# A change to a kernel

A Trainium2 kernel in raw Bass. Each change is traced through the code before it is run; then its result is given, and at the end why.

## The inputs

From the reference program:

~~~python
kernel_name = 'mk_adj_resnorm_d1_adj_r2_04494c'
_drawn_inputs = setup_inputs
def setup_inputs(seed: int=0):
    np.random.seed(seed)
    _w = jnp.asarray
    def _rec_inputs():
        import jax
        import jax.numpy as jnp
        _gk = jax.random.key(seed)
        x = -0.001003 + 1 * jax.random.normal(jax.random.fold_in(_gk, 1), (4096, 128), jnp.float32)
        _a = jax.random.bernoulli(jax.random.fold_in(_gk, 2), 0.00390625, (4096, 4096))
        adj = _a.astype(jnp.int32)
        return (x, adj)
    x, adj = _rec_inputs()
    def _L0_gnn_setup():
        import jax, jax.numpy as jnp
        import numpy as np
        IN_FEATURES = 128
        OUT_FEATURES = 128
        N_HEADS = 4
        N_HIDDEN = OUT_FEATURES // N_HEADS
        N_NODES = 3072
        SLOPE = 0.01
        MASK_VAL = -9000000000000000.0
        key = jax.random.key(seed)
        k1, k2, k3, k4 = jax.random.split(key, 4)
        h = jax.random.normal(k1, (N_NODES, IN_FEATURES), dtype=jnp.float32)
        adj_mat = jax.random.randint(k2, (N_NODES, N_NODES), 0, 2, dtype=jnp.int32)
        W = jax.random.normal(k3, (IN_FEATURES, N_HIDDEN * N_HEADS), dtype=jnp.float32) * (1.414 * np.sqrt(2.0 / (IN_FEATURES + N_HIDDEN * N_HEADS)))
        a = jax.random.normal(k4, (N_HEADS, 2 * N_HIDDEN, 1), dtype=jnp.float32) * (1.414 * np.sqrt(2.0 / (2 * N_HIDDEN + 1)))
        return {'h': h, 'adj_mat': adj_mat, 'W': W, 'a': a}
    _L0_gnn_all = _L0_gnn_setup()
    _L0_gnn_in = {k: v for k, v in _L0_gnn_all.items() if k in ('W', 'a')}
    del _L0_gnn_all
    return {'x': x, 'adj': adj, 'L0_gnn_W': _L0_gnn_in['W'], 'L0_gnn_a': _L0_gnn_in['a']}
def setup_inputs(seed=0):
    import zlib
    import numpy as np
    out = dict(_drawn_inputs(seed))
    spreads = {}
    factors = {}
    for name, (base, spread) in spreads.items():
        noise = np.random.default_rng([zlib.crc32(name.encode()), seed]).standard_normal(out[name].shape)
        drawn = base * np.exp(spread * noise) if base else spread * noise
        out[name] = jnp.asarray(drawn.astype(out[name].dtype))
    for name, factor in factors.items():
        out[name] = (out[name] * factor).astype(out[name].dtype)
    return out
~~~

## The kernel

This version passes the check below. Lines that stand in the diff are not repeated here, as marked.

~~~python
import concourse.bass as bass
from concourse import mybir
from contextlib import ExitStack
def graph_attention_residual_norm(
    nc: bass.Bass,
    x: bass.AP,
    adj: bass.AP,
    W: bass.AP,
    a: bass.AP,
    score_rows: bass.AP,
    out: bass.AP,
):
    fp32 = mybir.dt.float32
    bf16 = mybir.dt.bfloat16
    fp8 = mybir.dt.float8e4
    i32 = mybir.dt.int32
    u32 = mybir.dt.uint32
    u8 = mybir.dt.uint8
    ALU = mybir.AluOpType
    ACT = mybir.ActivationFunctionType
    AX = mybir.AxisListType
    N, F = x.shape
    H = a.shape[0]
    D = F // H
    K = D + 1
# ... lines 26 to 41 stand in the diff
    BANK = 512
    NB_ACC = NT // PER
    READS = NB_ACC // 2
    DVE_TILES = (1,)
    BY_MATMUL = (0, 1)
    ACT_STORES = tuple(range(0, STEPS, 2))
    CONVERT_SPAN = GROUPS - 8
    DVE_STORE_LAG, ACT_STORE_LAG = 4, 6
    JOIN_AT = 2
    FINISH_AT = (4, 6)
    X_AT = 10
    S4_AFTER = 8
    CONVERT_FIRST = 5
    BIG = float(2 ** 60)
    TINY = float(2.0 ** -100)
# ... lines 57 to 63 stand in the diff
    LATE_STORES = {0: (12, 13), 1: (14,), 2: (15,)}
    def dve_tiles(g):
        return DVE_TILES[g % len(DVE_TILES)]
    def j_by_matmul(g):
        return bool(BY_MATMUL[g % len(BY_MATMUL)])
    def act_stores(k):
        return k < STEPS or k % STEPS in ACT_STORES
    def stores_before(k, by_act):
        return sum(act_stores(i) == by_act for i in range(k))
    act_before = [0]
    dve_before = [0]
# ... lines 75 to 81 stand in the diff
        return ((s % H) * NB_ACC + j) % ACC
    def reads_before(s, j):
        had = [(s0, j0) for s0 in range(s) for j0 in range(NB_ACC) if bank_of(s0, j0) == bank_of(s, j)]
        return had[-1][0] * READS + had[-1][1] // 2 + 1 if had else None
    ctx = ExitStack()
    with ctx:
        def sb(name, shape, dt):
            return ctx.enter_context(nc.sbuf_tensor(name, shape, dt))
        def pb(name, shape, dt):
            return ctx.enter_context(nc.psum_tensor(name, shape, dt))
        def sem(name):
# ... lines 93 to 101 stand in the diff
        heads = sb("heads", [P, NT, H, K], fp32)
        joined = sb("joined", [P, NT, 2, K], fp32)
        y = sb("y", [P, NT, F], fp32)
        rden = sb("rden", [P, NT, H], fp32)
        stats = sb("stats", [P, NT, 6], fp32)
        moments = sb("moments", [P, NT, 2], fp32)
# ... lines 108 to 113 stand in the diff
        avec = sb("avec", [P, H, 2, D], fp32)
        wprod = sb("wprod", [P, H, 2, D], fp32)
        wa = sb("wa", [P, 2, H], fp32)
        wx = sb("wx", [P, H, K], fp32)
        xsum = sb("xsum", [P, XSUMS], fp32)
        sT = sb("sT", [P, N // P, H], fp32)
        t = sb("t", [P, T, H], fp32)
        tneg = sb("tneg", [P, T, H], fp32)
        tbig = sb("tbig", [P, T, H], fp32)
        eA = sb("eA", [P, T, H], fp32)
        eB = sb("eB", [P, T, H], fp32)
        ab = sb("ab", [P, N // P, H, 2], fp32)
        tmax = sb("tmax", [P, H], fp32)
        tcol = sb("tcol", [H, 1], fp32)
# ... lines 128 to 154 stand in the diff
        srow_in = [sem(f"srow_in{i}") for i in range(2)]
        s4_out, y_out = sem("s4_out"), sem("y_out")
        ident_ready, consts_ready = sem("ident_ready"), sem("consts_ready")
        pool_chain = sem("pool_chain")
        dve_chain = sem("dve_chain")
        wx_ready = sem("wx_ready")
        start_filled = sem("start_filled")
        start_read_act = sem("start_read_act")
        start_read_dve = sem("start_read_dve")
# ... lines 164 to 171 stand in the diff
        act_above, dve_above = sem("act_above"), sem("dve_above")
        i_ready, j_ready = sem("i_ready"), sem("j_ready")
        group_summed = sem("group_summed")
# ... lines 175 to 180 stand in the diff
            else:
                eng.wait_ge(start_read_act, u + 1 - sum(v < u for v in VECTOR_READS))
        def was_stored(eng, k):
            eng.wait_ge(stored_act if act_stores(k) else stored_dve, stores_before(k + 1, act_stores(k)))
        block = ctx.enter_context(nc.Block())
        x_tiles = x.rearrange("(b q r) f -> q b (r f)", q=P, r=R)
        x_rows = x.rearrange("(c j p) f -> c p j f", p=P, j=NT)
        out_rows = out.rearrange("(c j p) f -> c p j f", p=P, j=NT)
        @block.sync
        def _(sp):
            sp.dma_start(xq.rearrange("p b r f -> p b (r f)"), x_tiles).then_inc(x_in, 16)
            sp.dma_start(wraw[:, :], W).then_inc(w_in, 16)
            sp.dma_start(avec[:, :, :, :].rearrange("p h k d -> p (h k d)"),
                         a.rearrange("h e o -> (h e o)").partition_broadcast(P)).then_inc(a_in, 16)
            def load_adj(k):
                if k >= 2:
                    sp.wait_ge(rows_converted, k - 1)
                n, half = k // 2, k % 2
                sp.dma_start(adj_rows[:, k % 2, :],
                             adj[n * P:(n + 1) * P, half * HALF:(half + 1) * HALF]).then_inc(adj_in[k % 2], 16)
# ... lines 201 to 208 stand in the diff
                load_adj(k)
            start_was_read(sp, U_ST - 1)
            sp.dma_start(score_rows, s4).then_inc(s4_out, 16)
            load_adj(S4_AFTER)
            sp.wait_ge(s4_out, 16)
            load_srow(0)
            load_srow(1)
            sp.dma_start(y[:, :, :], x_rows[0]).then_inc(y_in, 16)
# ... lines 217 to 224 stand in the diff
                    if CONVERT_AT[i] == gc and k < NCH * STEPS:
                        load_adj(k)
                if gc == X_AT and c:
                    sp.wait_ge(y_normed, c)
                    sp.dma_start(out_rows[c - 1], y[:, :, :]).then_inc(y_out, 16)
                    sp.wait_ge(y_out, 16 * c)
                    sp.dma_start(y[:, :, :], x_rows[c]).then_inc(y_in, 16)
            sp.wait_ge(y_normed, NCH)
            sp.dma_start(out_rows[NCH - 1], y[:, :, :]).then_inc(y_out, 16)
            sp.wait_ge(y_out, 16 * NCH)
        @block.gpsimd
        def _(pool):
            made = [0]
            def link(ins):
                made[0] += 1
                ins.then_inc(pool_chain, 1)
                pool.wait_ge(pool_chain, made[0])
# ... lines 242 to 267 stand in the diff
                pool.tensor_tensor(rstd[:, :], rstd[:, :], power[:, :], ALU.pow).then_inc(rstd_ready, 1)
        @block.scalar
# ... lines 270 to 287 stand in the diff
                    store_edges(p // 4)
                    store_edges(p // 4 + 1)
# ... lines 290 to 318 stand in the diff
                    if STORE_AT[i] == gc and act_stores(STEPS + i):
                        store_edges((c + 1) * STEPS + i)
        @block.vector
        def _(dve):
            made = [0]
            def link(ins):
                made[0] += 1
                ins.then_inc(dve_chain, 1)
                dve.wait_ge(dve_chain, made[0])
            def convert(k):
                dve.wait_ge(adj_in[k % 2], 16 * (k // 2 + 1))
                if k >= 2:
                    dve.wait_ge(words_turned, k - 1)
                nc.vector.tensor_scalar(edge_rows[:, k % 2, :], adj_rows[:, k % 2, :], 0.0, EDGE,
# ... lines 333 to 346 stand in the diff
            w3 = wraw[:, :].rearrange("p (h d) -> p h d", h=H)
            link(nc.vector.tensor_tensor(wprod[:, :, :, :], w3.unsqueeze(2).broadcast_to([P, H, 2, D]),
                                         avec[:, :, :, :], ALU.mult))
            link(nc.vector.tensor_reduce(wa[:, :, :].rearrange("p k h -> p h k"), wprod[:, :, :, :], AX.X, ALU.add))
            nc.vector.tensor_copy(wx[:, :, 0:D], w3)
            nc.vector.tensor_copy(wx[:, :, D:K], wa[:, 1, :].unsqueeze(2)).then_inc(wx_ready, 1)
            for k in range(CONVERT_FIRST):
                convert(k)
            start_was_read(dve, U_MEAN - 1)
            link(nc.vector.tensor_copy(t[:, :, :], h1[:, :, :, D]))
            nc.vector.tensor_reduce(tmax[:, :], t[:, :, :].rearrange("p t h -> p h t"), AX.X,
                                    ALU.max).then_inc(tmax_ready, 1)
            nc.vector.memset(h1[:, :, :, D], 1.0)
            dve.wait_ge(consts_ready, 1)
            dve.wait_ge(start_filled, U_MEAN + 1)
# ... lines 362 to 369 stand in the diff
                                    ALU.mult).then_inc(tdiag_ready, 1)
# ... lines 371 to 376 stand in the diff
            dve.wait_ge(start_read_dve, len(VECTOR_READS))
            for to in (eA, eB):
# ... lines 379 to 418 stand in the diff
                    dve.wait_ge(stored_act, stores_before(STEPS * (c + 1), True))
                    if c and stores_before(STEPS * (c + 1), False):
                        dve.wait_ge(stored_dve, stores_before(STEPS * (c + 1), False))
                if g == 0:
                    dve.wait_ge(a_split, H)
                    dve.wait_ge(b_split, H)
                if g >= ISLOTS:
                    dve.wait_ge(group_summed, g - ISLOTS + 1)
                nc.vector.scalar_tensor_tensor(imat[:, g % ISLOTS, :].bitcast(u32),
                                               above[:, g % CSLOTS, :].bitcast(u32), I_SHIFT,
# ... lines 429 to 435 stand in the diff
                    dve.wait_ge(group_summed, j_groups[n - JSLOTS] + 1)
                nc.vector.tensor_tensor(jmat[:, n % JSLOTS, :].bitcast(u32), imat[:, g % ISLOTS, :].bitcast(u32),
# ... lines 438 to 444 stand in the diff
                    nc.vector.tensor_reduce(joined[:, i * NT // READS:(i + 1) * NT // READS, :, :], view, AX.X,
                                            ALU.add).then_inc(sums_read, 1)
                dve.wait_ge(sums_read, (s + 1) * READS)
                if s == 0:
                    dve.wait_ge(exp_done, 3)
                rows = ab[:, c * NT:(c + 1) * NT, h, :]
                link(nc.vector.tensor_tensor(joined[:, :, :, :], joined[:, :, :, :],
                                             rows.unsqueeze(3).broadcast_to([P, NT, 2, K]), ALU.mult))
                link(nc.vector.tensor_tensor(heads[:, :, h, :], joined[:, :, 0, :], joined[:, :, 1, :], ALU.add))
            def finish(c, part):
                if part == 0:
                    link(nc.vector.reciprocal(rden[:, :, :], heads[:, :, :, D]))
                    link(nc.vector.tensor_tensor(heads[:, :, :, 0:D], heads[:, :, :, 0:D],
                                                 rden[:, :, :].unsqueeze(3).broadcast_to([P, NT, H, D]), ALU.mult))
                    dve.wait_ge(y_in, 16 * (c + 1))
                    y4 = y[:, :, :].rearrange("p j (h d) -> p j h d", h=H)
                    link(nc.vector.tensor_tensor(y4, y4, heads[:, :, :, 0:D], ALU.add))
                    for j in range(NT):
                        last = nc.vector.bn_stats(stats[:, j, :], y[:, j, :])
                    link(last)
                    for j in range(NT):
                        last = nc.vector.bn_aggr(moments[:, j, :], stats[:, j, :])
                    last.then_inc(moments_ready, 1)
                else:
                    dve.wait_ge(rstd_ready, c + 1)
                    for j in range(NT):
                        last = nc.vector.tensor_scalar(y[:, j, :], y[:, j, :], moments[:, j, 0:1], rstd[:, j:j + 1],
                                                       ALU.subtract, ALU.mult)
# ... lines 473 to 479 stand in the diff
                for i in range(STEPS if c + 1 < NCH else 0):
                    if STORE_AT[i] == gc and not act_stores(STEPS + i):
                        store_edges((c + 1) * STEPS + i)
                    if CONVERT_AT[i] == gc:
                        convert((c + 1) * STEPS + i)
                if b == JOIN_AT and s:
                    join(s - 1)
                if not j_by_matmul(g):
                    make_j(g)
                if c and gc in FINISH_AT:
                    finish(c - 1, FINISH_AT.index(gc))
            join(NCH * H - 1)
            finish(NCH - 1, 0)
            finish(NCH - 1, 1)
        @block.tensor
        def _(pe):
            def turn_words(k):
                pe.wait_ge(rows_converted, k + 1)
                if k >= 2:
# ... lines 499 to 506 stand in the diff
                    start_was_read(pe, u - ACC)
# ... lines 508 to 528 stand in the diff
            nc.tensor.matmul(free_bank(U_MEAN)[0:XSUMS, 0:H * K], xsum[:, :],
                             wx[:, :, :].rearrange("p h k -> p (h k)"), start=True, stop=True).then_inc(start_filled, 1)
# ... lines 531 to 558 stand in the diff
                if not j_by_matmul(g):
                    pe.wait_ge(j_ready, j_before[g + 1])
                for j in range(NT):
                    bank = bank_of(s, j // PER)
                    if b == 0 and j % PER == 0:
                        had = reads_before(s, j // PER)
                        if had:
                            pe.wait_ge(sums_read, had)
                        nc.tensor.matmul(acc[:, bank, :, :], ones[:, :],
# ... lines 568 to 576 stand in the diff
                                             skip_group_check=True)
                            j_m = edges[:, c % 2, b, cols].bitcast(fp8)
                        else:
                            nc.tensor.matmul(to[:, 0:KP], i_m, weights[:, k, h, 0:KP], start=False, stop=False,
# ... lines 581 to 587 stand in the diff
    import concourse.bacc as bacc
    from concourse.bass_utils import run_bass_kernel_spmd
    nc = bacc.Bacc("TRN2", target_bir_lowering=False, num_devices=1)
    arrays = {"x": x, "adj": adj, "W": L0_gnn_W, "a": L0_gnn_a}
    arrays = {name: np.ascontiguousarray(value) for name, value in arrays.items()}
    args = [nc.dram_tensor(name, v.shape, mybir.dt.from_np(v.dtype), kind="ExternalInput").ap()
            for name, v in arrays.items()]
    heads = arrays["a"].shape[0]
    rows, features = arrays["x"].shape
    score_rows = nc.dram_tensor("score_rows", (heads, rows), mybir.dt.float32, kind="Internal").ap()
    out = nc.dram_tensor("out", (rows, features), mybir.dt.float32, kind="ExternalOutput").ap()
    graph_attention_residual_norm(nc, *args, score_rows, out)
    r = run_bass_kernel_spmd(nc, [arrays], core_ids=[0])
    return r.results[0]["out"]
~~~

## The check

Each version is built for the chip and then run in the instruction-level simulator with its race detector on. The run must end, and the outputs must be finite and agree with the reference within bounds. A version can fail by a data race, a semaphore race, a deadlock, NaN or inf, wrong values, a read of memory that it has not written, or a refusal by the build. The simulator fills memory that was never written with NaN and refuses most reads of bytes that still belong to an earlier tile.

## Change 1, to the kernel above

~~~diff
--- before.py
+++ after.py
@@ -26,16 +26,19 @@
     PARTS = 3
     KP = PARTS * K
     P = 128
-    R = 4
+    R = 2
     B = N // (P * R)
     T = B * R
+    GT = 4
+    GB = GT // R
+    G = T // GT
     CH = 1024
     NCH = N // CH
     NT = CH // P
     HB = B // 2
     HALF = N // 2
     STEPS = 2 * NT
-    GROUPS = H * B
+    GROUPS = H * G
     ALLG = NCH * GROUPS
     ACC = 6
     PER = 2
@@ -57,7 +60,7 @@
     EPS = 1e-5
     CSLOTS, ISLOTS, JSLOTS = 4, 3, 3
     EDGE, I_SHIFT = -0.125, 5
-    XSUMS = B
+    XSUMS = N // BANK
     CONVERT_AT = [i * CONVERT_SPAN // (STEPS - 1) for i in range(STEPS)]
     TURN_AT = [at + 1 for at in CONVERT_AT]
     STORE_AT = [at + (ACT_STORE_LAG if i in ACT_STORES else DVE_STORE_LAG) for i, at in enumerate(CONVERT_AT)]
@@ -75,7 +78,7 @@
     j_groups = [g for g in range(ALLG) if not j_by_matmul(g)]
     j_before = [0]
     for g in range(ALLG):
-        act_before.append(act_before[-1] + R - dve_tiles(g))
+        act_before.append(act_before[-1] + GT - dve_tiles(g))
         dve_before.append(dve_before[-1] + dve_tiles(g))
         j_before.append(j_before[-1] + (not j_by_matmul(g)))
     def bank_of(s, j):
@@ -93,9 +96,9 @@
             return ctx.enter_context(nc.semaphore(name))
         adj_rows = sb("adj_rows", [P, 2, HALF], i32)
         edge_rows = sb("edge_rows", [P, 2, HALF], fp8)
-        edges = sb("edges", [P, 2, B, CH * R], u8)
-        above = sb("above", [P, CSLOTS, CH * R], u8)
-        ij = sb("ij", [P, ISLOTS + JSLOTS, CH * R], u8)
+        edges = sb("edges", [P, 2, G, GB * CH * R], u8)
+        above = sb("above", [P, CSLOTS, GB * CH * R], u8)
+        ij = sb("ij", [P, ISLOTS + JSLOTS, GB * CH * R], u8)
         imat, jmat = ij[:, 0:ISLOTS, :], ij[:, ISLOTS:, :]
         weights = sb("weights", [P, T + 1, H, 2 * KP], bf16)
         srow = sb("srow", [P, 2, CH], fp32)
@@ -108,6 +111,7 @@
         rstd = sb("rstd", [P, NT], fp32)
         power = sb("power", [P, NT], fp32)
         ident = sb("ident", [P, P], fp32)
+        ident16 = sb("ident16", [P, P], bf16)
         ones = sb("ones", [P, P], bf16)
         onesf = sb("onesf", [H, P], fp32)
         wraw = sb("wraw", [P, F], fp32)
@@ -128,27 +132,40 @@
         tdiag = sb("tdiag", [H, H], fp32)
         tall = sb("tall", [P, H], fp32)
         meanw = sb("meanw", [P, H, K], fp32)
-        split_a = sb("split_a", [P, T + 1, K], fp32)
+        split = sb("split", [P, T * K], fp32)
         ij32 = ij[:, :, :].rearrange("p s c -> p (s c)").bitcast(fp32)
         h1 = ij32[:, 0:T * H * K].rearrange("p (t h k) -> p t h k", t=T, h=H)
-        split_b = ij32[:, T * H * K:T * H * K + (T + 1) * K].rearrange("p (t k) -> p t k", k=K)
-        early = edges[:, 1, :, :].rearrange("p b c -> p (b c)").bitcast(fp32)
+        late_above = above[:, CSLOTS - 3:, :].rearrange("p s c -> p (s c)").bitcast(fp32)[:, 0:2 * T * K].rearrange(
+            "p (z c) -> p z c", z=2)
+        def split_a(h):
+            return late_above[:, h % 2, :].rearrange("p (t k) -> p t k", k=K)
+        def split_b(h):
+            at = (split[:, :], ij32[:, T * H * K:T * H * K + T * K])[h % 2]
+            return at.rearrange("p (t k) -> p t k", k=K)
+        def part_of(h, side, part):
+            return weights[:, 0:T, h, side * KP + part * K:side * KP + (part + 1) * K]
+        early = edges[:, 1, :, :].rearrange("p g c -> p (g c)").bitcast(fp32)
         xq = early[:, 0:T * F].rearrange("p (b r f) -> p b r f", b=B, r=R)
         xT = early[:, T * F:2 * T * F]
         s4 = early[0:H, 0:N]
         acc_all = pb("acc_all", [P, ACC, PER, BANK // PER], fp32)
         acc = acc_all[:, :, :, 0:2 * KP]
-        tr = [pb(f"tr{i}", [P, BANK], fp32) for i in range(2)]
+        tr = [pb(f"tr{i}", [P, 2 * BANK], bf16) for i in range(2)]
+        def columns(i, j):
+            first = (i // R) * CH * R + i % R
+            if j is None:
+                return slice(first, first + CH * R - R + 1, R)
+            return slice(first + j * P * R, first + (j + 1) * P * R - R + 1, R)
         def start_bank(u):
             return acc_all[:, u % ACC, :, :].rearrange("p j c -> p (j c)")
         U_XT = 0
-        U_PROJ = U_XT + B
+        U_PROJ = U_XT + N // BANK
         U_MEAN = U_PROJ + T // 2
         U_TMAX = U_MEAN + 1
-        U_S4 = U_TMAX + 1
+        U_TALL = U_TMAX + 1
+        U_S4 = U_TALL + 1
         U_ST = U_S4 + N // BANK
-        U_TALL = U_ST + 1
-        U_ALL = U_TALL + 1
+        U_ALL = U_ST + 1
         VECTOR_READS = (U_MEAN, U_TMAX, U_TALL)
         x_in, w_in, a_in, y_in = sem("x_in"), sem("w_in"), sem("a_in"), sem("y_in")
         adj_in = [sem(f"adj_in{i}") for i in range(2)]
@@ -164,8 +181,13 @@
         tmax_ready, tdiag_ready = sem("tmax_ready"), sem("tdiag_ready")
         t_ready = sem("t_ready")
         exp_in, exp_done = sem("exp_in"), sem("exp_done")
-        mean_ready = sem("mean_ready")
+        a_residual1, a_residual2 = sem("a_residual1"), sem("a_residual2")
+        b_product = sem("b_product")
+        b_residual1, b_residual2 = sem("b_residual1"), sem("b_residual2")
+        b_high = sem("b_high")
+        a_middle, b_middle = sem("a_middle"), sem("b_middle")
         a_split, b_split = sem("a_split"), sem("b_split")
+        mean_split = sem("mean_split")
         rows_converted = sem("rows_converted")
         words_turned = sem("words_turned")
         stored_act, stored_dve = sem("stored_act"), sem("stored_dve")
@@ -175,6 +197,10 @@
         sums_read = sem("sums_read")
         rden_ready, added = sem("rden_ready"), sem("added")
         moments_ready, rstd_ready, y_normed = sem("moments_ready"), sem("rstd_ready"), sem("y_normed")
+        def store_place(k):
+            c, n, half = k // STEPS, k // 2 % NT, k % 2
+            blocks = edges[:, c % 2, :, :].rearrange("p g (b x) -> p (g b) x", b=GB)
+            return blocks[:, half * HB:(half + 1) * HB, n * P * R:(n + 1) * P * R]
         def start_was_read(eng, u):
             if u in VECTOR_READS:
                 eng.wait_ge(start_read_dve, sum(v <= u for v in VECTOR_READS))
@@ -201,8 +227,8 @@
             def load_srow(s):
                 c, h = s // H, s % H
                 if s >= 2:
-                    sp.wait_ge(act_above, act_before[(s - 1) * B])
-                    sp.wait_ge(dve_above, dve_before[(s - 1) * B])
+                    sp.wait_ge(act_above, act_before[(s - 1) * G])
+                    sp.wait_ge(dve_above, dve_before[(s - 1) * G])
                 sp.dma_start(srow[:, s % 2, :],
                              score_rows[h, c * CH:(c + 1) * CH].partition_broadcast(P)).then_inc(srow_in[s % 2], 16)
             for k in range(S4_AFTER):
@@ -217,8 +243,8 @@
             for k in range(S4_AFTER + 1, STEPS + 2):
                 load_adj(k)
             for g in range(ALLG):
-                c, gc, s = g // GROUPS, g % GROUPS, g // B
-                if g % B == 0 and s >= 1 and s + 1 < NCH * H:
+                c, gc, s = g // GROUPS, g % GROUPS, g // G
+                if g % G == 0 and s >= 1 and s + 1 < NCH * H:
                     load_srow(s + 1)
                 for i in range(STEPS):
                     k = (c + 1) * STEPS + i + 2
@@ -242,26 +268,25 @@
             link(pool.memset(ident[:, :], 0.0))
             pool.affine_select(out=ident[:, :], in_=ident[:, :], compare_op=ALU.not_equal, fill=1.0,
                                base=0, pattern=[[-1, P]], channel_multiplier=1).then_inc(ident_ready, 1)
+            pool.wait_ge(ident_ready, 1)
+            link(pool.tensor_copy(ident16[:, :], ident[:, :]))
             link(pool.memset(ones[:, :], 1.0))
             link(pool.memset(power[:, :], -0.5))
             link(pool.memset(meanw[:, :, :], 0.0))
             pool.memset(onesf[:, :], 1.0).then_inc(consts_ready, 1)
             pool.wait_ge(exp_done, 2)
             link(pool.tensor_scalar(eB[:, :, :], eB[:, :, :], -1.0, 0.0, ALU.mult, ALU.add))
-            for h in range(H):
-                w = weights[:, :, h, KP:2 * KP].rearrange("p t (c k) -> p t c k", k=K)
-                if h:
-                    pool.wait_ge(b_split, h)
-                link(pool.tensor_tensor(split_b[:, 0:T, :], h1[:, :, h, :],
-                                        eB[:, :, h:h + 1].broadcast_to([P, T, K]), ALU.mult))
-                if h == 0:
-                    pool.wait_ge(mean_ready, 1)
-                link(pool.tensor_copy(split_b[:, T, :], meanw[:, h, :]))
-                link(pool.tensor_copy(w[:, :, 0, :], split_b))
-                link(pool.tensor_tensor(split_b, split_b, w[:, :, 0, :], ALU.subtract))
-                link(pool.tensor_copy(w[:, :, 1, :], split_b))
-                link(pool.tensor_tensor(split_b, split_b, w[:, :, 1, :], ALU.subtract))
-                pool.tensor_copy(w[:, :, 2, :], split_b).then_inc(b_split, 1)
+            for pair in range(0, H, 2):
+                for h in (pair, pair + 1):
+                    if h >= 2:
+                        pool.wait_ge(b_split, h - 1)
+                    pool.tensor_tensor(split_b(h), h1[:, :, h, :],
+                                       eB[:, :, h:h + 1].broadcast_to([P, T, K]), ALU.mult).then_inc(b_product, 1)
+                for part in range(2):
+                    for h in (pair, pair + 1):
+                        pool.wait_ge((b_high, b_middle)[part], h + 1)
+                        pool.tensor_tensor(split_b(h), split_b(h), part_of(h, 1, part),
+                                           ALU.subtract).then_inc((b_residual1, b_residual2)[part], 1)
             for c in range(NCH):
                 pool.wait_ge(moments_ready, c + 1)
                 link(pool.tensor_scalar(rstd[:, :], moments[:, :, 1], 1.0, EPS, ALU.mult, ALU.add))
@@ -270,18 +295,18 @@
         def _(act):
             def store_edges(k):
                 act.wait_ge(words_turned, k + 1)
-                c, n, half = k // STEPS, k // 2 % NT, k % 2
+                c = k // STEPS
                 if k == STEPS + min(ACT_STORES, default=0):
                     act.wait_ge(start_filled, U_ALL)
                     act.wait_ge(s4_out, 16)
                 if c >= 2:
                     act.wait_ge(group_summed, (c - 1) * GROUPS)
-                to = edges[:, c % 2, half * HB:(half + 1) * HB, n * P * R:(n + 1) * P * R].bitcast(fp32)
-                act.copy(to, tr[k % 2][:, :].rearrange("p (b n) -> p b n", b=HB)).then_inc(stored_act, 1)
-            for k in range(B):
+                act.copy(store_place(k).bitcast(fp32), tr[k % 2][:, :].bitcast(fp32).rearrange("p (b n) -> p b n", b=HB)
+                         ).then_inc(stored_act, 1)
+            for k in range(N // BANK):
                 act.wait_ge(start_filled, U_XT + k + 1)
-                nc.scalar.activation(xT[:, k * BANK:(k + 1) * BANK].rearrange("f (q r) -> f r q", r=R),
-                                     start_bank(U_XT + k).rearrange("f (r q) -> f r q", r=R), ACT.Identity,
+                nc.scalar.activation(xT[:, k * BANK:(k + 1) * BANK].rearrange("f (b q r) -> f b r q", b=GB, r=R),
+                                     start_bank(U_XT + k).rearrange("f (b r q) -> f b r q", b=GB, r=R), ACT.Identity,
                                      accum_out=xsum[:, k:k + 1]).then_inc(start_read_act, 1)
             for p in range(T // 2):
                 if p % 8 == 0:
@@ -290,29 +315,46 @@
                 act.wait_ge(start_filled, U_PROJ + p + 1)
                 act.copy(h1[:, 2 * p:2 * p + 2, :, :].rearrange("p t h k -> p (t h k)"),
                          start_bank(U_PROJ + p)[:, 0:2 * H * K]).then_inc(start_read_act, 1)
+            act.wait_ge(exp_in, 1)
+            nc.scalar.activation(eA[:, :, :], eA[:, :, :], ACT.Exp).then_inc(exp_done, 1)
+            nc.scalar.activation(eB[:, :, :], eB[:, :, :], ACT.Exp, scale=0.01).then_inc(exp_done, 1)
             for k in range(N // BANK):
                 act.wait_ge(start_filled, U_S4 + k + 1)
                 act.copy(s4[:, k * BANK:(k + 1) * BANK], start_bank(U_S4 + k)[0:H, :]).then_inc(start_read_act, 1)
+                if k % 4 == 3:
+                    store_edges(4 + k // 2 - 1)
+                    store_edges(4 + k // 2)
             act.wait_ge(start_filled, U_ST + 1)
             act.copy(sT[:, :, :].rearrange("p i h -> p (i h)"),
                      start_bank(U_ST)[:, 0:(N // P) * H]).then_inc(start_read_act, 1)
-            act.wait_ge(exp_in, 1)
-            nc.scalar.activation(eA[:, :, :], eA[:, :, :], ACT.Exp).then_inc(exp_done, 1)
-            nc.scalar.activation(eB[:, :, :], eB[:, :, :], ACT.Exp, scale=0.01).then_inc(exp_done, 1)
-            act.wait_ge(exp_in, 2)
-            nc.scalar.activation(ab[:, :, :, :], ab[:, :, :, :], ACT.Exp).then_inc(exp_done, 1)
-            for k in range(4, min(LATE_STORES[0])):
+            early_stores = list(range(8, min(LATE_STORES[0])))
+            for pair in range(0, H, 2):
+                for part in range(PARTS):
+                    for h in (pair, pair + 1):
+                        if part:
+                            act.wait_ge((a_residual1, a_residual2)[part - 1], h + 1)
+                            act.copy(part_of(h, 0, part), split_a(h)).then_inc((a_middle, a_split)[part - 1], 1)
+                        act.wait_ge((b_product, b_residual1, b_residual2)[part], h + 1)
+                        act.copy(part_of(h, 1, part), split_b(h)).then_inc((b_high, b_middle, b_split)[part], 1)
+                    if early_stores and part == 1:
+                        store_edges(early_stores.pop(0))
+                if pair == 0:
+                    act.wait_ge(exp_in, 2)
+                    nc.scalar.activation(ab[:, :, :, :], ab[:, :, :, :], ACT.Exp).then_inc(exp_done, 1)
+            for k in early_stores:
                 store_edges(k)
             act.wait_ge(t_ready, 1)
             for g in range(ALLG):
-                c, gc, h, b, s = g // GROUPS, g % GROUPS, g // B % H, g % B, g // B
+                c, gc, h, b, s = g // GROUPS, g % GROUPS, g // G % H, g % G, g // G
                 if b == 0:
                     act.wait_ge(srow_in[s % 2], 16 * (s // 2 + 1))
+                if g == 1:
+                    act.wait_ge(a_split, H)
                 if g >= CSLOTS:
                     act.wait_ge(i_ready, g - CSLOTS + 1)
-                for r in range(R - dve_tiles(g)):
-                    nc.scalar.activation(above[:, g % CSLOTS, r:CH * R:R], srow[:, s % 2, :], ACT.Sigmoid,
-                                         bias=tbig[:, b * R + r, h:h + 1], scale=BIG).then_inc(act_above, 1)
+                for i in range(GT - dve_tiles(g)):
+                    nc.scalar.activation(above[:, g % CSLOTS, columns(i, None)], srow[:, s % 2, :], ACT.Sigmoid,
+                                         bias=tbig[:, b * GT + i, h:h + 1], scale=BIG).then_inc(act_above, 1)
                 for k in LATE_STORES.get(g, ()):
                     store_edges(k)
                 for i in range(STEPS if c + 1 < NCH else 0):
@@ -333,14 +375,13 @@
                                         ALU.is_gt, ALU.mult, saturate=False).then_inc(rows_converted, 1)
             def store_edges(k):
                 dve.wait_ge(words_turned, k + 1)
-                c, n, half = k // STEPS, k // 2 % NT, k % 2
+                c = k // STEPS
                 if c == 1:
                     dve.wait_ge(start_filled, U_ALL)
                     dve.wait_ge(s4_out, 16)
                 if c >= 2:
                     dve.wait_ge(group_summed, (c - 1) * GROUPS)
-                to = edges[:, c % 2, half * HB:(half + 1) * HB, n * P * R:(n + 1) * P * R].bitcast(u32)
-                nc.vector.tensor_copy(to, tr[k % 2][:, :].bitcast(u32).rearrange("p (b n) -> p b n", b=HB)
+                nc.vector.tensor_copy(store_place(k).bitcast(u32), tr[k % 2][:, :].bitcast(u32).rearrange("p (b n) -> p b n", b=HB)
                                       ).then_inc(stored_dve, 1)
             dve.wait_ge(w_in, 16)
             dve.wait_ge(a_in, 16)
@@ -362,8 +403,7 @@
             link(nc.vector.tensor_scalar(meanw[0:XSUMS, :, :].rearrange("p h k -> p (h k)"),
                                          start_bank(U_MEAN)[0:XSUMS, 0:H * K], TINY, None,
                                          ALU.mult))
-            nc.vector.memset(meanw[0:XSUMS, :, D], TINY * (N // XSUMS)).then_inc(mean_ready, 1)
-            dve.wait_ge(mean_ready, 1)
+            link(nc.vector.memset(meanw[0:XSUMS, :, D], TINY * (N // XSUMS)))
             dve.wait_ge(start_filled, U_TMAX + 1)
             link(nc.vector.tensor_reduce(tcol[:, :], start_bank(U_TMAX)[0:H, 0:P], AX.X, ALU.max))
             nc.vector.tensor_scalar(tdiag[:, :], ident[0:H, 0:H], tcol[:, :], None,
@@ -371,6 +411,12 @@
             dve.sem_inc(start_read_dve, 2)
             nc.vector.tensor_scalar(tneg[:, :, :], t[:, :, :], -1.0, None, ALU.mult)
             nc.vector.tensor_scalar(tbig[:, :, :], t[:, :, :], BIG, None, ALU.mult).then_inc(t_ready, 1)
+            both = weights[:, T, :, :].rearrange("p h (z c k) -> p h z c k", z=2, k=K)
+            for part in range(PARTS):
+                link(nc.vector.tensor_copy(both[:, :, :, part, :], meanw[:, :, :].unsqueeze(2).broadcast_to([P, H, 2, K])))
+                if part < PARTS - 1:
+                    link(nc.vector.tensor_tensor(meanw[:, :, :], meanw[:, :, :], both[:, :, 0, part, :], ALU.subtract))
+            nc.vector.sem_inc(mean_split, 1)
             convert(CONVERT_FIRST)
             dve.wait_ge(start_filled, U_TALL + 1)
             nc.vector.tensor_copy(tall[:, :], start_bank(U_TALL)[:, 0:H]).then_inc(start_read_dve, 1)
@@ -379,40 +425,48 @@
                 last = nc.vector.tensor_tensor(to[:, :, :], t[:, :, :],
                                                tall[:, :].unsqueeze(1).broadcast_to([P, T, H]), ALU.subtract)
             last.then_inc(exp_in, 1)
-            start_was_read(dve, U_ST)
-            link(nc.vector.tensor_tensor(sT[:, :, :], sT[:, :, :],
-                                         tall[:, :].unsqueeze(1).broadcast_to([P, N // P, H]), ALU.add))
-            nc.vector.tensor_scalar(ab[:, :, :, 0], sT[:, :, :], 0.99, 0.0, ALU.mult, ALU.min)
-            nc.vector.tensor_scalar(ab[:, :, :, 1], sT[:, :, :], -0.99, 0.0, ALU.mult,
-                                    ALU.min).then_inc(exp_in, 1)
             def compare(g):
-                h, b, s = g // B % H, g % B, g // B
+                h, b, s = g // G % H, g % G, g // G
                 n = dve_tiles(g)
                 if n and b < 2:
                     dve.wait_ge(srow_in[s % 2], 16 * (s // 2 + 1))
+                if n and g == 1:
+                    dve.wait_ge(a_split, H)
                 if n and g >= CSLOTS:
                     dve.wait_ge(i_ready, g - CSLOTS + 1)
-                for r in range(R - n, R):
-                    nc.vector.tensor_scalar(above[:, g % CSLOTS, r:CH * R:R], srow[:, s % 2, :],
-                                            tneg[:, b * R + r, h:h + 1], None, ALU.is_ge).then_inc(dve_above, 1)
+                for i in range(GT - n, GT):
+                    nc.vector.tensor_scalar(above[:, g % CSLOTS, columns(i, None)], srow[:, s % 2, :],
+                                            tneg[:, b * GT + i, h:h + 1], None, ALU.is_ge).then_inc(dve_above, 1)
             dve.wait_ge(exp_done, 1)
-            for h in range(H):
-                w = weights[:, :, h, 0:KP].rearrange("p t (c k) -> p t c k", k=K)
-                if h:
-                    dve.wait_ge(a_split, h)
-                nc.vector.tensor_tensor(split_a[:, 0:T, :], h1[:, :, h, :],
-                                        eA[:, :, h:h + 1].broadcast_to([P, T, K]), ALU.mult)
-                link(nc.vector.tensor_copy(split_a[:, T, :], meanw[:, h, :]))
-                link(nc.vector.tensor_copy(w[:, :, 0, :], split_a[:, :, :]))
-                link(nc.vector.tensor_tensor(split_a[:, :, :], split_a[:, :, :], w[:, :, 0, :], ALU.subtract))
-                link(nc.vector.tensor_copy(w[:, :, 1, :], split_a[:, :, :]))
-                link(nc.vector.tensor_tensor(split_a[:, :, :], split_a[:, :, :], w[:, :, 1, :], ALU.subtract))
-                nc.vector.tensor_copy(w[:, :, 2, :], split_a[:, :, :]).then_inc(a_split, 1)
-                left = STEPS - CONVERT_FIRST - 1
-                for k in range(left * h // H, left * (h + 1) // H):
-                    convert(CONVERT_FIRST + 1 + k)
+            todo = list(range(CONVERT_FIRST + 1, STEPS))
+            for pair in range(0, H, 2):
+                for h in (pair, pair + 1):
+                    if h >= 2:
+                        dve.wait_ge(a_split, h - 1)
+                    link(nc.vector.tensor_tensor(split_a(h), h1[:, :, h, :],
+                                                 eA[:, :, h:h + 1].broadcast_to([P, T, K]), ALU.mult))
+                    link(nc.vector.tensor_copy(part_of(h, 0, 0), split_a(h)))
+                    nc.vector.tensor_tensor(split_a(h), split_a(h), part_of(h, 0, 0),
+                                            ALU.subtract).then_inc(a_residual1, 1)
+                convert(todo.pop(0))
+                convert(todo.pop(0))
+                for h in (pair, pair + 1):
+                    dve.wait_ge(a_middle, h + 1)
+                    nc.vector.tensor_tensor(split_a(h), split_a(h), part_of(h, 0, 1),
+                                            ALU.subtract).then_inc(a_residual2, 1)
+                convert(todo.pop(0))
+                if pair == 0:
+                    convert(todo.pop(0))
+                    start_was_read(dve, U_ST)
+                    link(nc.vector.tensor_tensor(sT[:, :, :], sT[:, :, :],
+                                                 tall[:, :].unsqueeze(1).broadcast_to([P, N // P, H]), ALU.add))
+                    nc.vector.tensor_scalar(ab[:, :, :, 0], sT[:, :, :], 0.99, 0.0, ALU.mult, ALU.min)
+                    nc.vector.tensor_scalar(ab[:, :, :, 1], sT[:, :, :], -0.99, 0.0, ALU.mult,
+                                            ALU.min).then_inc(exp_in, 1)
+            for k in todo:
+                convert(k)
             def make_i(g):
-                c, b = g // GROUPS, g % B
+                c, b = g // GROUPS, g % G
                 dve.wait_ge(act_above, act_before[g + 1])
                 dve.wait_ge(dve_above, dve_before[g + 1])
                 if g % GROUPS == 0:
@@ -429,7 +483,7 @@
                                                edges[:, c % 2, b, :].bitcast(u32), ALU.logical_shift_left,
                                                ALU.bitwise_and).then_inc(i_ready, 1)
             def make_j(g):
-                c, b = g // GROUPS, g % B
+                c, b = g // GROUPS, g % G
                 n = j_before[g]
                 dve.wait_ge(i_ready, g + 1)
                 if n >= JSLOTS:
@@ -438,7 +492,7 @@
                                         edges[:, c % 2, b, :].bitcast(u32), ALU.bitwise_xor).then_inc(j_ready, 1)
             def join(s):
                 c, h = s // H, s % H
-                dve.wait_ge(group_summed, (s + 1) * B)
+                dve.wait_ge(group_summed, (s + 1) * G)
                 for i in range(READS):
                     first = bank_of(s, 2 * i)
                     view = acc[:, first:first + 2, :, :].rearrange("p b j (z c k) -> p (b j) z k c", z=2, k=K)
@@ -473,7 +527,7 @@
                     last.then_inc(y_normed, 1)
             compare(0)
             for g in range(ALLG):
-                c, gc, b, s = g // GROUPS, g % GROUPS, g % B, g // B
+                c, gc, b, s = g // GROUPS, g % GROUPS, g % G, g // G
                 if g + 1 < ALLG:
                     compare(g + 1)
                 make_i(g)
@@ -499,8 +553,8 @@
                     was_stored(pe, k - 2)
                 for b in range(HB):
                     last = nc.tensor.transpose(tr[k % 2][:, b * P:(b + 1) * P],
-                                               edge_rows[:, k % 2, b * P * R:(b + 1) * P * R].bitcast(fp32),
-                                               ident[:, :])
+                                               edge_rows[:, k % 2, b * P * R:(b + 1) * P * R].bitcast(bf16),
+                                               ident16[:, :])
                 last.then_inc(words_turned, 1)
             def free_bank(u):
                 if u >= ACC:
@@ -508,21 +562,22 @@
                 return start_bank(u)
             pe.wait_ge(ident_ready, 1)
             pe.wait_ge(x_in, 16)
-            for k in range(B):
+            for k in range(N // BANK):
                 to = free_bank(U_XT + k)
-                for r in range(R):
-                    last = nc.tensor.transpose(to[:, r * P:(r + 1) * P], xq[:, k, r, :], ident[:, :])
+                for i in range(GT):
+                    last = nc.tensor.transpose(to[:, i * P:(i + 1) * P], xq[:, k * GB + i // R, i % R, :], ident[:, :])
                 last.then_inc(start_filled, 1)
             pe.wait_ge(wx_ready, 1)
+            pe.wait_ge(consts_ready, 1)
             for p in range(T // 2):
                 if p % 8 == 0:
                     turn_words(p // 4)
                     turn_words(p // 4 + 1)
                 to = free_bank(U_PROJ + p)
-                start_was_read(pe, U_XT + min(p // 2, B - 1))
+                start_was_read(pe, U_XT + p // 2)
                 for z in range(2):
                     k = 2 * p + z
-                    nodes = xT[:, (k // R) * BANK + k % R:(k // R + 1) * BANK:R]
+                    nodes = xT[:, (k // R) * P * R + k % R:(k // R + 1) * P * R:R]
                     last = nc.tensor.matmul(to[:, z * H * K:(z + 1) * H * K], nodes,
                                             wx[:, :, :].rearrange("p h k -> p (h k)"), start=True, stop=True)
                 last.then_inc(start_filled, 1)
@@ -531,28 +586,32 @@
             to = free_bank(U_TMAX)
             pe.wait_ge(tmax_ready, 1)
             nc.tensor.transpose(to[0:H, 0:P], tmax[:, :], ident[:, :]).then_inc(start_filled, 1)
+            to = free_bank(U_TALL)
+            pe.wait_ge(tdiag_ready, 1)
+            nc.tensor.matmul(to[:, 0:H], onesf[:, :], tdiag[:, :], start=True, stop=True).then_inc(start_filled, 1)
             for k in range(N // BANK):
                 nc.tensor.matmul(free_bank(U_S4 + k)[0:H, :], wa[:, 0, :], xT[:, k * BANK:(k + 1) * BANK],
                                  start=True, stop=True).then_inc(start_filled, 1)
+                if k % 4 == 3:
+                    turn_words(4 + k // 2 - 1)
+                    turn_words(4 + k // 2)
             to = free_bank(U_ST)
             for i in range(N // P):
                 last = nc.tensor.matmul(to[:, i * H:(i + 1) * H], xT[:, i * P:(i + 1) * P], wa[:, 0, :],
                                         start=True, stop=True)
             last.then_inc(start_filled, 1)
-            to = free_bank(U_TALL)
-            pe.wait_ge(tdiag_ready, 1)
-            pe.wait_ge(consts_ready, 1)
-            nc.tensor.matmul(to[:, 0:H], onesf[:, :], tdiag[:, :], start=True, stop=True).then_inc(start_filled, 1)
-            for k in range(4, STEPS):
+            for k in range(8, STEPS):
                 turn_words(k)
             for u in range(U_ALL - ACC, U_ALL):
                 start_was_read(pe, u)
             for g in range(ALLG):
-                c, gc, h, b, s = g // GROUPS, g % GROUPS, g // B % H, g % B, g // B
+                c, gc, h, b, s = g // GROUPS, g % GROUPS, g // G % H, g % G, g // G
                 for i in range(STEPS if c + 1 < NCH else 0):
                     if TURN_AT[i] == gc:
                         turn_words((c + 1) * STEPS + i)
                 if b == 0 and c == 0:
+                    if h == 0:
+                        pe.wait_ge(mean_split, 1)
                     pe.wait_ge(a_split, h + 1)
                     pe.wait_ge(b_split, h + 1)
                 pe.wait_ge(i_ready, g + 1)
@@ -568,9 +627,9 @@
                                          weights[:, T, h, :].unsqueeze(1).broadcast_to([P, PER, 2 * KP]),
                                          start=True, stop=False, skip_group_check=True)
                     to = acc[:, bank, j % PER, :]
-                    for r in range(R):
-                        k = b * R + r
-                        cols = slice(j * P * R + r, (j + 1) * P * R, R)
+                    for i in range(GT):
+                        k = b * GT + i
+                        cols = columns(i, j)
                         i_m = imat[:, g % ISLOTS, cols].bitcast(fp8)
                         if j_by_matmul(g):
                             nc.tensor.matmul(to, i_m, weights[:, k, h, :], start=False, stop=False,
@@ -581,7 +640,7 @@
                                              skip_group_check=True)
                             j_m = jmat[:, j_before[g] % JSLOTS, cols].bitcast(fp8)
                         last = nc.tensor.matmul(to[:, KP:2 * KP], j_m, weights[:, k, h, KP:2 * KP], start=False,
-                                                stop=(b == B - 1 and r == R - 1), skip_group_check=True)
+                                                stop=(b == G - 1 and i == GT - 1), skip_group_check=True)
                 last.then_inc(group_summed, 1)
 def kernel(x, adj, L0_gnn_W, L0_gnn_a):
     import numpy as np
~~~

### Trace

1. The hunks, in order.
- Constants: R=2, so B=16 and T=32. New GT=4, GB=2, G=8; HB=8; GROUPS=32 as before.
- XSUMS = N//BANK = 8; `act_before` counts GT.
- `edges`, `above`, `ij` get shape factors GB\*CH\*R=4096.
- `ident16` is new. `split_a` moves onto `above` slots 1 to 3, `split_b` onto `split` and `ij32`. `tr` becomes bf16, 1024 wide; `columns`, `part_of` and `store_place` are new.
- U numbering: XT 0, PROJ 8, MEAN 24, TMAX 25, TALL 26, S4 27, ST 35, ALL 36.
- Semaphores: `mean_ready` goes; the a_/b_ residual, middle, high, product and `mean_split` semaphores come.
- SP: B becomes G. Pool: `ident16`, then products and residuals in pairs.
- ACT: the `eA` and `eB` exps move before S4, stores 4 to 7 move inside S4, the split copies are new, and g==1 gains a wait.
- DVE: mean row split, paired splitting, conversions interleaved.
- PE: bf16 transposes, TALL before S4, turns 4 to 7 inside S4, new column slices.

2. Space. Growth is `ident16` 256 plus `split` 4224 minus old `split_a` 4356, which is 124 bytes. The total: adj_rows 16384, edge_rows 4096, edges 65536, above 16384, ij 24576, weights 52272, srow 8192, heads 4224, joined 2112, y 4096 give 197872. The statistics tensors add 448, ident/ident16/ones/onesf 1536, wraw to xsum 3152, sT, t family and ab 4096, tmax to meanw 580, split 4224: 211908. The Trainium skill's SBUF page gives about 208 KiB (about 212,800) usable, so about 900 bytes remain. Rounding the few odd-sized tensors to 32 bytes costs about 124. It fits. PSUM is 6 + 2 banks; `tr` is 1024\*2 = 2048 bytes, one bank.

3. Does the word layout stay consistent? `edge_rows[..., b*256:(b+1)*256].bitcast(bf16)` is 128 words; partition q of `tr` holds nodes b\*256+2q+{0,1} for each row. `store_place` views [P,16,2048] and takes [P,8,256]; as fp32 that is [P,8,64], matching `tr` 512/8. `columns(3, 7)` starts at 2049+1792=3841 and stops at 4096: 128 bytes, in bounds. `columns(i, None)` has 1024. Weight tile k=4b+i means block 2b+i//2, parity i%2. `h1` tile k uses `xT[(k//2)*256 + k%2 :: 2]`, the same nodes. `xq[:, 2k+i//2, i%2]` goes to slot i of the bank, and ACT unpacks `(b r q)` into `(b q r)`, so xT is in natural order, which s4 and sT need. Consistent.

4. Are bf16 transposes of these bytes exact? Bytes are 0x80 (−0) or 0xA0 (−0.125). The bf16 words 0x8080, 0x80A0, 0xA080, 0xA0A0 have nonzero exponents and are finite, so no subnormal or NaN arises. Output dtype equals input dtype, and each run is 128 elements on a 4-byte boundary, the form in which the Trainium skill's PSUM page says each element lands at its own address. The reads go back out as 4-byte words. Closed.

5. `ident16`: pool waits `ident_ready`, links the copy, later raises `consts_ready`. PE now waits `consts_ready` before `turn_words(0)`. Ordered.

6. Bank counts. PE fills in U order, ACT reads XT, PROJ, S4, ST, DVE reads 24, 25, 26. `free_bank(30)` needs `start_read_dve`>=1, `free_bank(32)` needs 3. `start_was_read(U_ST-1)` wants 32 ACT reads = 8+16+8. `U_ST` wants 33. PROJ p reads xT columns p\*256, in bank p//2, which is what it waits for.

7. Can the start deadlock? `convert(4)` needs `words_turned`>=3, from `turn_words(2)` at p=8; that needs store 0, done by ACT at p=0. `convert(5)` needs 4. PE's TALL waits `tdiag_ready`, which needs only MEAN and TMAX. DVE raises `exp_in`=1 after TALL, so ACT's exps run before S4. PE at k=3 turns 4 and 5 (rows 6, available from `convert(5)`); ACT stores them after copy k=3. At k=7 PE needs rows 7 and 8 from `convert(6)`, `convert(7)`. DVE reaches them after `exp_done`>=1 and the first residuals; `convert(7)` needs 6 turned, which exists. `load_adj(7)` needs 6 converted. No cycle.

8. Pair 0 later. ACT makes `a_middle` 1 and 2 before `store_edges(8)`. That store needs `turn_words(8)`, so `convert(8)`, which DVE issues after the two `a_middle` waits. Its `load_adj(8)` comes after the s4 DMA and rows>=7. `convert(9)` needs 8 turned. Then `exp_in` becomes 2, which ACT awaits only after part 2; part 2 needs `a_residual2`, already issued. Pair 1: `convert(10)` and `(11)` need 9 and 10 turned; `turn_words(9)` needs store 7. ACT `store_edges(9)` follows. `convert(12)` needs 11 turned, with store 8 done. The rest, 13, 14, 15, need 12, 13, 14 turned, so stores 9, 10, 11: ACT issues the leftover 10 and 11 before `t_ready`. The todo list has ten entries, with 4+3+3 consumed. Stores 12, 13 at g=0, 14 at g=1, 15 at g=2 need only `above` slots below 4, while `make_i(0)` waits for all 16. It drains.

9. Is the aliasing of `split_a` on `above` safe? `above[:, 1:]` bytes: 2\*1056\*4 = 8448, in slots 1, 2 and 256 bytes of 3. Group 0 writes slot 0 only. Both ACT and DVE wait `a_split`>=4 at g==1 before slot 1, and `a_split` is raised by the last reader after `a_residual2`. Closed. `split_b` odd h lies at floats 4224 to 5280 of 6144; `make_i(0)` waits `a_split` and `b_split` 4.

10. Same-engine hazards in the split. DVE links product and high part, and its first residual returns through `a_residual1`, ACT, `a_middle`. Pool has `b_product`, ACT, `b_high`, then `b_residual1`, ACT, `b_middle`. Buffers are reused at h>=2 after `a_split`>=h-1 and `b_split`>=h-1, the right predecessors. Each semaphore has one incrementing engine. PE's `a_split` wait covers the DVE high part and the ACT middle part through those chains.

11. Mean row. `both` is [P,H,2,3,K]; each copy and subtraction is linked, in `meanw` fp32, then `mean_split`. PE waits for it before the first `weights[:, T]` read. The old code wrote the same unnegated mean on both sides. XSUMS stays 8 and N//XSUMS 512. No printed line still uses `mean_ready`.

12. Main loop. s=g//8, `act_before` grows by 3, `dve_before` by 1, and `load_srow` waits use (s-1)\*G. `stop` falls at b=7, i=3. JOIN_AT=2 is below G. All agree.

13. Weighing: no fault remains. The riskiest new access is the `split_a` overlay on `above` slots 1 to 3, closed by `if g == 1: act.wait_ge(a_split, H)` and its DVE twin. The second is the ACT/DVE/PE interleave around `store_edges(8)`, which steps 7 and 8 walk through without a cycle. The residual risk is the narrow SBUF margin and the builder's view of the new patterns. The forecast is that it passes.

Verdict before the run: it passes the check (chance of passing: 88 in 100).

### Result

The version passed the check.

## Why change 1 passed

A near version deadlocked:

~~~text
DeadlockException: Deadlock detected!
simulate(): machine quiescent with 38 timeline(s) still parked — deadlock:
  core 0 I-1100: parked on SemWait { wait: SyncWait { sync_type: semaphore, id: 116, ant_name: Some("start_read_act"), wait_mode: sem_ge_imm, wait_value: Some(33), wait_reg: None }, receive_overhead_ns: 7 }
  core 0 I-267: parked on SemWait { wait: SyncWait { sync_type: semaphore, id: 128, ant_name: Some("b_high"), wait_mode: sem_ge_imm, wait_value: Some(1), wait_reg: None }, receive_overhead_ns: 35 }
[cut]
~~~

From that version to this one:

~~~diff
--- before.py
+++ after.py
@@ -426,10 +426,4 @@
                                                tall[:, :].unsqueeze(1).broadcast_to([P, T, H]), ALU.subtract)
             last.then_inc(exp_in, 1)
-            start_was_read(dve, U_ST)
-            link(nc.vector.tensor_tensor(sT[:, :, :], sT[:, :, :],
-                                         tall[:, :].unsqueeze(1).broadcast_to([P, N // P, H]), ALU.add))
-            nc.vector.tensor_scalar(ab[:, :, :, 0], sT[:, :, :], 0.99, 0.0, ALU.mult, ALU.min)
-            nc.vector.tensor_scalar(ab[:, :, :, 1], sT[:, :, :], -0.99, 0.0, ALU.mult,
-                                    ALU.min).then_inc(exp_in, 1)
             def compare(g):
                 h, b, s = g // G % H, g % G, g // G
@@ -464,4 +458,10 @@
                 if pair == 0:
                     convert(todo.pop(0))
+                    start_was_read(dve, U_ST)
+                    link(nc.vector.tensor_tensor(sT[:, :, :], sT[:, :, :],
+                                                 tall[:, :].unsqueeze(1).broadcast_to([P, N // P, H]), ALU.add))
+                    nc.vector.tensor_scalar(ab[:, :, :, 0], sT[:, :, :], 0.99, 0.0, ALU.mult, ALU.min)
+                    nc.vector.tensor_scalar(ab[:, :, :, 1], sT[:, :, :], -0.99, 0.0, ALU.mult,
+                                            ALU.min).then_inc(exp_in, 1)
             for k in todo:
                 convert(k)
~~~

The weakest place is the startup ring between DVE, PE and ACT. After the S4 fill at `k == 7`, PE runs `turn_words(6)` and `turn_words(7)` before the ST matmuls. They need `rows_converted` 7 and 8, so `convert(6)` and `convert(7)`. ACT copies ST, its 33rd start read, only after storing 6 and 7.

In the near version DVE reached `start_was_read(dve, U_ST)` with only `convert(0)` to `convert(5)` issued. It waited for 33 start reads, ACT and PE waited for rows 7, and those rows waited behind DVE's wait. The message shows a wait parked on `start_read_act` 33. It is likely DVE's; PE's final loop has the same value but lies behind the stuck turn. Pool's `b_high` 1 is a follower: ACT raises it after the ST copy.

Here DVE issues `convert(todo.pop(0))` twice before its first `a_middle` wait, which also depends on ACT passing ST. The U_ST wait comes after `convert(9)`, which needs 8 words turned, the last by `turn_words(7)`, ahead of ST. ACT asks for `exp_in` 2 only after pair 0's splits, so the later `ab` work closes no ring. The rule, that a wait must not precede on its queue the work it depends on, comes from the code and the message.

On a chip. No chip run of this version is shown, and a pass in the simulator leaves that open.

The trace in hindsight. The forecast was right. Steps 7 and 8 decided it: they place `convert(6)` and `convert(7)` ahead of ST and `exp_in` 2 after part 2.
Step 7 is false in "which needs only MEAN and TMAX": DVE's `tdiag` also stands behind `convert(0)` to `convert(4)`, the `start_was_read` wait for `U_MEAN - 1` and `consts_ready`.
Step 8 is false in "need only `above` slots below 4": stores 12 to 15 need `words_turned` 13 to 16, and store 14 at g=1 stands behind `a_split` 4.
Neither adds a cycle. The remaining numbers recount, 211908 bytes and about 900 spare among them. The pass settles the doubt about the SBUF margin and about the builder's view of the patterns.

To carry over. When startup work is interleaved across in-order queues, list for each wait the work that stands behind it on the same queue, and check that the awaited increment needs none of it, here `convert(6)` and `convert(7)` against the ST read.
